# A change to a kernel

A Trainium2 kernel in Tile for eight cores. Each change is traced through the code before it is run; then its result is given, and at the end why.

## The inputs

From the reference program:

~~~python
kernel_name = 'mk_prb_d2_jaxref_r8_f3952d'
~~~

The reference program's inputs, by name, type and shape, before any split over the cores:

~~~text
L0_attn_x: bfloat16 [16, 512, 128]
L0_attn_Wq: bfloat16 [128, 128]
L0_attn_bq: bfloat16 [128]
L0_attn_Wk: bfloat16 [128, 128]
L0_attn_bk: bfloat16 [128]
L0_attn_Wv: bfloat16 [128, 128]
L0_attn_bv: bfloat16 [128]
L0_attn_Wo: bfloat16 [128, 128]
L0_attn_bo: bfloat16 [128]
L0_attn_R: bfloat16 [8, 8]
L0_ffn_rms_w: bfloat16 [128]
L0_ffn_gate_w: bfloat16 [8, 128]
L0_ffn_W1: bfloat16 [8, 128, 512]
L0_ffn_b1: bfloat16 [8, 512]
L0_ffn_W2: bfloat16 [8, 512, 128]
L0_ffn_b2: bfloat16 [8, 128]
L1_attn_W_DQ: bfloat16 [64, 8]
L1_attn_W_UQ: bfloat16 [8, 64]
L1_attn_W_DKV: bfloat16 [128, 8]
L1_attn_W_UKV: bfloat16 [16, 128]
L1_attn_W_QR: bfloat16 [64, 8]
L1_attn_W_KR: bfloat16 [64, 8]
L1_attn_W_O: bfloat16 [8, 8]
L1_attn_q_norm_w: bfloat16 [8]
L1_attn_k_norm_w: bfloat16 [8]
L1_ffn_centroids: bfloat16 [8, 128]
L1_ffn_w1: bfloat16 [8, 128, 512]
L1_ffn_b1: bfloat16 [8, 512]
L1_ffn_w2: bfloat16 [8, 512, 128]
L1_ffn_b2: bfloat16 [8, 128]
L1_ffn_gamma: bfloat16 [8, 128]
L1_ffn_beta: bfloat16 [8, 128]
~~~

## The kernel

This version passes the check below.

~~~python
from concourse import bass, mybir
F32 = mybir.dt.float32
BF = mybir.dt.bfloat16
F16 = mybir.dt.float16
I32 = mybir.dt.int32
U32 = mybir.dt.uint32
AF = mybir.ActivationFunctionType
ALU = mybir.AluOpType
AX = mybir.AxisListType
def input_shard_spec():
    return {"L0_attn_x": (("core_a", "core_b", "hbm"), None, None)}
def kernel(tc, ins, outs):
    nc = tc.nc
    out = outs[0]
    V, S, G, T = nc.vector, nc.scalar, nc.gpsimd, nc.tensor
    with (
        tc.sbuf_pool(name="const", bufs=1) as cp,
        tc.sbuf_pool(name="work", bufs=2) as wp,
        tc.psum_pool(name="ps", bufs=2) as pp,
        tc.tile_pool(name="dr", bufs=1, space=bass.MemoryType.DRAM) as dp,
    ):
        def pa(dt=F32):
            return pp.tile([128, 2, 512], dt, tag="A", name="psA", bufs=2)
        def pb(dt=F32):
            return pp.tile([128, 512], dt, tag="B", name="psB", bufs=2)
        def pc(dt=F32, shape=(128, 512)):
            return pp.tile(list(shape), dt, tag="C", name="psC", bufs=2)
        def ct(shape, dt, name):
            return cp.tile(shape, dt, name=name)
        NT = 15
        NS = NT * 128
        x = ct([128, 8, 128], BF, "x")
        for b in range(2):
            nc.sync.dma_start(out=x[:, 4 * b : 4 * b + 4, :], in_=ins["L0_attn_x"][b].rearrange("(t p) d -> p t d", p=128))
        gate = ct([8, 128], BF, "gate")
        nc.scalar.dma_start(out=gate[:], in_=ins["L0_ffn_gate_w"][:, :])
        rmsw8 = ct([8, 128], BF, "rmsw8")
        nc.scalar.dma_start(out=rmsw8[:], in_=ins["L0_ffn_rms_w"][None, :].broadcast_to([8, 128]))
        Wqkvo = ct([128, 4, 128], BF, "Wqkvo")
        for i, n in enumerate(("Wq", "Wk", "Wv", "Wo")):
            nc.scalar.dma_start(out=Wqkvo[:, i, :], in_=ins["L0_attn_" + n][:, :])
        Rrep = ct([128, 8], BF, "Rrep")
        for h in range(16):
            nc.gpsimd.dma_start(out=Rrep[8 * h : 8 * h + 8, :], in_=ins["L0_attn_R"][:, :])
        bqkv = ct([3, 128], BF, "bqkv")
        for i, n in enumerate(("bq", "bk", "bv")):
            nc.scalar.dma_start(out=bqkv[i : i + 1, :], in_=ins["L0_attn_" + n][None, :])
        b2r = ct([8, 2, 128], BF, "b2r")
        nc.scalar.dma_start(out=b2r[:, 0, :], in_=ins["L0_ffn_b2"][:, :])
        nc.scalar.dma_start(out=b2r[:, 1, :], in_=ins["L1_ffn_b2"][:, :])
        bor = ct([1, 128], BF, "bor")
        nc.scalar.dma_start(out=bor[:], in_=ins["L0_attn_bo"][None, :])
        b1r = ct([8, 2, 512], BF, "b1r")
        nc.scalar.dma_start(out=b1r[:, 0, :], in_=ins["L0_ffn_b1"][:, :])
        nc.scalar.dma_start(out=b1r[:, 1, :], in_=ins["L1_ffn_b1"][:, :])
        W1 = [ct([128, 8, 512], BF, f"W1_{l}") for l in range(2)]
        W2 = [ct([128, 8, 4, 128], BF, f"W2_{l}") for l in range(2)]
        for l, (n1, n2) in enumerate((("L0_ffn_W1", "L0_ffn_W2"), ("L1_ffn_w1", "L1_ffn_w2"))):
            for e in range(0, 8, 2):
                nc.sync.dma_start(out=W1[l][:, e : e + 2, :], in_=ins[n1][e : e + 2].rearrange("e d f -> d e f"))
                for ee in (e, e + 1):
                    nc.sync.dma_start(out=W2[l][:, ee, :, :], in_=ins[n2][ee].rearrange("(c f) d -> f c d", f=128))
        wdq = ct([64, 8], BF, "wdq")
        nc.gpsimd.dma_start(out=wdq[:], in_=ins["L1_attn_W_DQ"][:, :])
        wuq = ct([8, 64], BF, "wuq")
        nc.gpsimd.dma_start(out=wuq[:], in_=ins["L1_attn_W_UQ"][:, :])
        wdkv = ct([128, 8], BF, "wdkv")
        nc.gpsimd.dma_start(out=wdkv[:], in_=ins["L1_attn_W_DKV"][:, :])
        wukv = ct([16, 128], BF, "wukv")
        nc.gpsimd.dma_start(out=wukv[:], in_=ins["L1_attn_W_UKV"][:, :])
        wukvv = ct([8, 128], BF, "wukvv")
        nc.gpsimd.dma_start(out=wukvv[:], in_=ins["L1_attn_W_UKV"][8:16, :])
        wqr = ct([64, 8], BF, "wqr")
        nc.gpsimd.dma_start(out=wqr[:], in_=ins["L1_attn_W_QR"][:, :])
        wkr = ct([64, 8], BF, "wkr")
        nc.gpsimd.dma_start(out=wkr[:], in_=ins["L1_attn_W_KR"][:, :])
        wo8 = ct([8, 8], BF, "wo8")
        nc.gpsimd.dma_start(out=wo8[:], in_=ins["L1_attn_W_O"][:, :])
        nw = ct([128, 2, 8], BF, "nw")
        nc.gpsimd.dma_start(out=nw[:, 0, :], in_=ins["L1_attn_q_norm_w"][None, :].broadcast_to([128, 8]))
        nc.gpsimd.dma_start(out=nw[:, 1, :], in_=ins["L1_attn_k_norm_w"][None, :].broadcast_to([128, 8]))
        cent = ct([8, 128], BF, "cent")
        nc.gpsimd.dma_start(out=cent[:], in_=ins["L1_ffn_centroids"][:, :])
        gb = ct([8, 2, 128], BF, "gb")
        nc.gpsimd.dma_start(out=gb[:, 0, :], in_=ins["L1_ffn_gamma"][:, :])
        nc.gpsimd.dma_start(out=gb[:, 1, :], in_=ins["L1_ffn_beta"][:, :])
        S.preload_act_table_set("natural_log_exp_and_others")
        idf = ct([128, 128], F32, "idf")
        V.memset(idf[:], 1.0)
        G.affine_select(idf[:], idf[:], pattern=[[1, 128]], compare_op=ALU.is_equal, fill=0.0, base=0, channel_multiplier=-1)
        idb = ct([128, 128], BF, "idb")
        V.tensor_copy(idb[:], idf[:])
        idh = ct([128, 128], F16, "idh")
        V.tensor_copy(idh[:], idf[:])
        oneb = ct([128, 128], BF, "oneb")
        V.memset(oneb[:], 1.0)
        oneh = ct([128, 128], F16, "oneh")
        V.memset(oneh[:], 1.0)
        lt = ct([128, 128], BF, "lt")
        G.affine_select(lt[:], oneb[:], pattern=[[1, 128]], compare_op=ALU.is_gt, fill=0.0, base=0, channel_multiplier=-1)
        epsc = ct([128, 5], F32, "epsc")
        for i, v in enumerate((1e-5, 1e-6, 1.1920929e-07, 1e-8, 0.0)):
            V.memset(epsc[:, i : i + 1], v)
        rev = ct([128, 8], F32, "rev")
        G.iota(rev[:], pattern=[[-1, 8]], base=8, channel_multiplier=0, allow_small_or_imprecise_dtypes=True)
        t128 = ct([128, NT], F32, "t128")
        G.iota(t128[:], pattern=[[128, NT]], base=0, channel_multiplier=0, allow_small_or_imprecise_dtypes=True)
        pidx = ct([128, 1], F32, "pidx")
        G.iota(pidx[:], pattern=[[0, 1]], base=0, channel_multiplier=1, allow_small_or_imprecise_dtypes=True)
        slot = ct([128, NT], F32, "slot")
        G.iota(slot[:], pattern=[[128, NT]], base=0, channel_multiplier=1, allow_small_or_imprecise_dtypes=True)
        iorow = ct([128, NS], F16, "iorow")
        G.iota(iorow[:], pattern=[[1, NS]], base=0, channel_multiplier=0, allow_small_or_imprecise_dtypes=True)
        bmask = ct([128, 16], F32, "bmask")
        V.memset(bmask[:], 1.0)
        G.affine_select(bmask[:], bmask[:], pattern=[[-8, 16]], compare_op=ALU.is_ge, fill=0.0, base=0, channel_multiplier=1)
        G.affine_select(bmask[:], bmask[:], pattern=[[8, 16]], compare_op=ALU.is_ge, fill=0.0, base=7, channel_multiplier=-1)
        def rsqrt(dst, src, eps_i, scale=1.0):
            S.activation(dst, src, AF.Ln, bias=epsc[:, eps_i : eps_i + 1], scale=scale)
            S.activation(dst, dst, AF.Exp, scale=-0.5)
        def ln_stats(src, n, eps2):
            st = wp.tile([128, n, 6], F32, tag="st", name="st")
            mv = wp.tile([128, n, 2], F32, tag="mv", name="mv")
            for t in range(n):
                V.bn_stats(st[:, t, :], src[:, t, :])
                V.bn_aggr(mv[:, t, :], st[:, t, :])
            rs = wp.tile([128, n], F32, tag="rs", name="rs")
            rsqrt(rs[:], mv[:, :, 1], 0)
            vn = wp.tile([128, n], F32, tag="vn", name="vn")
            V.tensor_tensor(vn[:], rs[:], rs[:], op=ALU.mult)
            V.tensor_tensor(vn[:], vn[:], mv[:, :, 1], op=ALU.mult)
            rx = wp.tile([128, n], F32, tag="rx", name="rx")
            rsqrt(rx[:], vn[:], eps2)
            V.tensor_tensor(rx[:], rx[:], rs[:], op=ALU.mult)
            return mv, rs, rx
        gf = ct([8, 128], F32, "gf")
        V.tensor_tensor(gf[:], gate[:], rmsw8[:], op=ALU.mult)
        gm = ct([8, 1], F32, "gm")
        V.reduce_sum(gm[:], gf[:], axis=AX.X)
        V.tensor_scalar(gm[:], gm[:], 1.0 / 128.0, None, op0=ALU.mult)
        V.tensor_scalar(gf[:], gf[:], gm[:, 0:1], None, op0=ALU.subtract)
        ghl = ct([128, 2, 8], BF, "ghl")
        pg = pc()
        T.matmul(pg[:, 0:8], lhsT=gf[:], rhs=idf[0:8, 0:8], start=True, stop=True)
        V.tensor_copy(ghl[:, 0, :], pg[:, 0:8])
        V.tensor_tensor(ghl[:, 1, :], pg[:, 0:8], ghl[:, 0, :], op=ALU.subtract)
        xT = ct([128, 1024], BF, "xT")
        for b in range(2):
            pt = pc(BF, (128, 1024))
            for t in range(4):
                T.transpose(pt[:, 128 * t : 128 * t + 128], x[:, 4 * b + t, :], idb[:])
            S.copy(xT[:, 512 * b : 512 * b + 512], pt[:, 0:512])
        mv0, rs0, rx0 = ln_stats(x, 8, 1)
        pg = pc()
        for t in range(8):
            T.matmul(pg[:, 8 * t : 8 * t + 8], lhsT=xT[:, 128 * t : 128 * t + 128], rhs=ghl[:, 0, :], start=True, stop=False)
            T.matmul(pg[:, 8 * t : 8 * t + 8], lhsT=xT[:, 128 * t : 128 * t + 128], rhs=ghl[:, 1, :], start=False, stop=True)
        lg0 = ct([128, 8, 8], F32, "lg0")
        V.tensor_tensor(lg0[:], pg[:, 0:64].rearrange("p (t e) -> p t e", e=8), rx0[:].unsqueeze(2).broadcast_to([128, 8, 8]), op=ALU.mult)
        def route(lg, nm):
            def r(shape, dt, k):
                return cp.tile(shape, dt, name=f"r{nm}_{k}")
            mx = r([128, 8], F32, "mx")
            V.reduce_max(mx[:], lg[:], axis=AX.X)
            bc = lambda a: a.unsqueeze(2).broadcast_to([128, 8, 8])
            rv = rev[:].unsqueeze(1).broadcast_to([128, 8, 8])
            f = r([128, 8, 8], F32, "f")
            V.tensor_tensor(f[:], lg[:], bc(mx[:]), op=ALU.is_ge)
            V.tensor_tensor(f[:], f[:], rv, op=ALU.mult)
            ix = r([128, 8], F32, "ix")
            V.reduce_max(ix[:], f[:], axis=AX.X)
            oh = r([128, 8, 8], BF, "oh")
            V.tensor_tensor(oh[:], rv, bc(ix[:]), op=ALU.is_equal)
            ohf = oh[:].rearrange("p t e -> p (t e)")
            pr = pc()
            T.matmul(pr[:, 0:64], lhsT=lt[:], rhs=ohf, start=True, stop=True)
            for k in range(1, 8):
                T.matmul(pr[:, 8 * k : 64], lhsT=oneb[:], rhs=ohf[:, 0 : 64 - 8 * k], start=False, stop=True, skip_group_check=True)
            pn = pc()
            for k in range(8):
                T.matmul(pn[:, 0:8], lhsT=oneb[:], rhs=oh[:, k, :], start=(k == 0), stop=(k == 7))
            ni = r([128, 8], I32, "ni")
            V.tensor_scalar(ni[:], pn[:, 0:8], 127.0, None, op0=ALU.add)
            V.tensor_scalar(ni[:], ni[:], 7, 7, op0=ALU.logical_shift_right, op1=ALU.logical_shift_left)
            pad = r([128, 8], F32, "pad")
            V.tensor_copy(pad[:], ni[:])
            end = r([128, 8], F32, "end")
            zr = r([128, 8], F32, "zr")
            V.memset(zr[:], 0.0)
            V.tensor_tensor_scan(end[:], pad[:], zr[:], 0.0, op0=ALU.add, op1=ALU.add)
            stt = r([128, 8], F32, "stt")
            V.tensor_tensor(stt[:], end[:], pad[:], op=ALU.subtract)
            V.tensor_tensor(f[:], pr[:, 0:64].rearrange("p (t e) -> p t e", e=8), stt[:].unsqueeze(1).broadcast_to([128, 8, 8]), op=ALU.add)
            V.tensor_tensor(f[:], f[:], oh[:], op=ALU.mult)
            dest = r([128, 8], F32, "dest")
            V.reduce_sum(dest[:], f[:], axis=AX.X)
            cmp_ = r([128, NT, 8], F32, "cmp")
            V.tensor_tensor(cmp_[:], end[:].unsqueeze(1).broadcast_to([128, NT, 8]), t128[:].unsqueeze(2).broadcast_to([128, NT, 8]), op=ALU.is_le)
            et = r([128, NT], F32, "et")
            V.reduce_sum(et[:], cmp_[:], axis=AX.X)
            V.tensor_scalar(et[:], et[:], 7.0, None, op0=ALU.min)
            eo = r([128, NT], I32, "eo")
            V.tensor_scalar(eo[:], et[:], 512.0, None, op0=ALU.mult)
            ot = r([8, NT], BF, "ot")
            V.tensor_scalar(ot[:], et[0:8, :], pidx[0:8, 0:1], None, op0=ALU.is_equal)
            return mx, oh, dest, eo, ot
        mx0, oh0, dest0, eo0, ot0 = route(lg0, 0)
        def bias_cols(lhs_of, ot, nm):
            pbx = pc()
            for c in range(4):
                T.matmul(pbx[:, NT * c : NT * c + NT], lhsT=lhs_of(c), rhs=ot[:], start=True, stop=True)
            bsel = ct([128, 4, NT], F32, nm)
            V.tensor_copy(bsel[:].rearrange("p c t -> p (c t)"), pbx[:, 0 : 4 * NT])
            return bsel
        xr = ct([128, 8, 128], F16, "xr")
        for t in range(8):
            V.tensor_scalar(xr[:, t, :], x[:, t, :], mv0[:, t, 0:1], rx0[:, t : t + 1], op0=ALU.subtract, op1=ALU.mult)
        rwT = ct([128, 1], F32, "rwT")
        pt = pc(BF, (128, 1024))
        T.transpose(pt[:, 0:8], rmsw8[:], idb[0:8, 0:8])
        V.tensor_copy(rwT[:], pt[:, 0:1])
        xgT = ct([128, NS], F16, "xgT")
        for k in range(0, NS, 512):
            n = min(512, NS - k)
            pgx = pc()
            P = wp.tile([128, 5120], F16, tag="PT", name="P")[:, 0:4096].rearrange("p (t s) -> p t s", t=8)
            for t in range(8):
                V.tensor_scalar(P[:, t, 0:n], iorow[:, k : k + n], dest0[:, t : t + 1], None, op0=ALU.is_equal)
            for t in range(8):
                T.matmul(pgx[:, 0:n], lhsT=xr[:, t, :], rhs=P[:, t, 0:n], start=(t == 0), stop=(t == 7))
            S.mul(xgT[:, k : k + n], pgx[:, 0:n], rwT[:, 0:1])
        dg = wp.tile([128, 5120], F16, tag="PT", name="dg")[:, 0:1024].rearrange("p (t s) -> p t s", t=8)
        for t in range(8):
            V.tensor_scalar(dg[:, t, :], idh[:], dest0[:, t : t + 1], None, op0=ALU.mult)
        drow = ct([128, 1024], F16, "drow")
        for b in range(2):
            pd = pc()
            T.matmul(pd[:], lhsT=oneh[:], rhs=dg[:, 4 * b : 4 * b + 4, :].rearrange("p t d -> p (t d)"), start=True, stop=True)
            S.copy(drow[:, 512 * b : 512 * b + 512], pd[:])
        bsel0 = bias_cols(lambda c: b1r[:, 0, 128 * c : 128 * c + 128], ot0, "bsel0")
        ex = ct([128, 8, 8], F32, "ex")
        V.tensor_tensor(ex[:], lg0[:], mx0[:].unsqueeze(2).broadcast_to([128, 8, 8]), op=ALU.subtract)
        S.activation(ex[:], ex[:], AF.Exp)
        sc = ct([128, 8], F32, "sc")
        V.reduce_sum(sc[:], ex[:], axis=AX.X)
        V.reciprocal(sc[:], sc[:])
        RI = ct([128, 2, 128], F32, "RI")
        S.mul(RI[:, 0, :], idf[:], 0.25)
        Rs = ct([128, 8], F32, "Rs")
        S.mul(Rs[:], Rrep[:], 8.0 ** -0.5)
        V.tensor_tensor(
            RI[:, 1, :].rearrange("p (h m) -> p h m", h=16),
            Rs[:].unsqueeze(1).broadcast_to([128, 16, 8]),
            bmask[:].unsqueeze(2).broadcast_to([128, 16, 8]), op=ALU.mult)
        Wf = ct([128, 4, 128], F32, "Wf")
        V.tensor_copy(Wf[:], Wqkvo[:])
        wm = ct([128, 4], F32, "wm")
        V.reduce_sum(wm[:], Wf[:], axis=AX.X)
        V.tensor_scalar(wm[:], wm[:], 1.0 / 128.0, None, op0=ALU.mult)
        for i in range(3):
            V.tensor_scalar(Wf[:, i, :], Wf[:, i, :], wm[:, i : i + 1], None, op0=ALU.subtract)
        NW = 640
        Whi = ct([128, NW], BF, "Whi")
        Wlo = ct([128, NW], BF, "Wlo")
        WoT = ct([128, 128], F32, "WoT")
        p1 = pb()
        for i in range(2):
            for j in range(2):
                T.matmul(p1[:, (j * 2 + i) * 128 : (j * 2 + i) * 128 + 128], lhsT=Wf[:, i, :], rhs=RI[:, j, :], start=True, stop=True)
        p2 = pb()
        T.matmul(p2[:, 0:128], lhsT=Wf[:, 2, :], rhs=idf[:], start=True, stop=True)
        T.matmul(p2[:, 128:256], lhsT=Wf[:, 3, :], rhs=idf[:], start=True, stop=True)
        S.copy(Whi[:, 0:512], p1[:])
        V.tensor_tensor(Wlo[:, 0:512], p1[:], Whi[:, 0:512], op=ALU.subtract)
        S.copy(Whi[:, 512:640], p2[:, 0:128])
        V.tensor_tensor(Wlo[:, 512:640], p2[:, 0:128], Whi[:, 512:640], op=ALU.subtract)
        S.copy(WoT[:], p2[:, 128:256])
        bqf = ct([3, 128], F32, "bqf")
        V.tensor_copy(bqf[:], bqkv[:])
        pq = pc()
        T.transpose(pq[:, 0:3], bqf[:], idf[0:3, 0:3])
        bcol = ct([128, 3], F32, "bcol")
        V.tensor_copy(bcol[:], pq[:, 0:3])
        bb = ct([128, 3, 128], F32, "bb")
        for i in range(3):
            V.tensor_copy(bb[:, i, :], bcol[:, i : i + 1].broadcast_to([128, 128]))
        bias = ct([128, NW], F32, "bias")
        p1 = pb()
        p2 = pb()
        for i in range(2):
            for j in range(2):
                T.matmul(p1[:, (j * 2 + i) * 128 : (j * 2 + i) * 128 + 128], lhsT=bb[:, i, :], rhs=RI[:, j, :], start=True, stop=True)
        T.matmul(p2[:, 0:128], lhsT=bb[:, 2, :], rhs=idf[:], start=True, stop=True)
        S.copy(bias[:, 0:512], p1[:])
        S.copy(bias[:, 512:640], p2[:, 0:128])
        x1 = ct([128, 8, 128], F32, "x1")
        for b in range(2):
            qk = wp.tile([128, 4, 512], F32, tag="qk", name="qk", bufs=1)
            vv = wp.tile([128, 4, 128], F32, tag="vv", name="vv", bufs=1)
            pvx = pb()
            for t in range(4):
                tt = 4 * b + t
                p1 = pa()
                xt = xT[:, 128 * tt : 128 * tt + 128]
                T.matmul(p1[:, 0, :], lhsT=xt, rhs=Whi[:, 0:512], start=True, stop=False)
                T.matmul(p1[:, 0, :], lhsT=xt, rhs=Wlo[:, 0:512], start=False, stop=True)
                T.matmul(p1[:, 1, 0:128], lhsT=xt, rhs=Whi[:, 512:640], start=True, stop=False)
                T.matmul(p1[:, 1, 0:128], lhsT=xt, rhs=Wlo[:, 512:640], start=False, stop=True)
                V.scalar_tensor_tensor(qk[:, t, :], p1[:, 0, :], rs0[:, tt : tt + 1], bias[:, 0:512], op0=ALU.mult, op1=ALU.add)
                V.scalar_tensor_tensor(vv[:, t, :], p1[:, 1, 0:128], rs0[:, tt : tt + 1], bias[:, 512:640], op0=ALU.mult, op1=ALU.add)
            sq = wp.tile([128, 4, 256], F32, tag="sq", name="sq", bufs=1)
            S.activation(sq[:], qk[:, :, 0:256], AF.Square)
            ss = wp.tile([128, 4, 32], F32, tag="ss", name="ss")
            V.reduce_sum(ss[:], sq[:].rearrange("p t (h d) -> p t h d", d=8), axis=AX.X)
            for t in range(4):
                G.tensor_tensor(
                    qk[:, t, 256:512].rearrange("p (h d) -> p h d", d=8), qk[:, t, 256:512].rearrange("p (h d) -> p h d", d=8),
                    ss[:, t, :].unsqueeze(2).broadcast_to([128, 32, 8]), op=ALU.subtract)
            phi = wp.tile([128, 4, 256], F32, tag="phi", name="phi", bufs=1)
            S.activation(phi[:], qk[:, :, 256:512], AF.Exp)
            z = wp.tile([128, 4, 16], F32, tag="z", name="z")
            V.reduce_sum(z[:], phi[:, :, 0:128].rearrange("p t (h d) -> p t h d", d=8), axis=AX.X)
            V.tensor_scalar(z[:], z[:], 1e-8, None, op0=ALU.add)
            V.reciprocal(z[:], z[:])
            for t in range(4):
                G.tensor_tensor(
                    phi[:, t, 0:128].rearrange("p (h d) -> p h d", d=8), phi[:, t, 0:128].rearrange("p (h d) -> p h d", d=8),
                    z[:, t, :].unsqueeze(2).broadcast_to([128, 16, 8]), op=ALU.mult)
            pk = pc()
            for t in range(4):
                T.matmul(pk[:, 0:128], lhsT=vv[:, t, :], rhs=phi[:, t, 128:256], start=(t == 0), stop=(t == 3))
            kvT = wp.tile([128, 128], F32, tag="kvT", name="kvT")
            V.tensor_tensor(kvT[:].rearrange("p (h d) -> p h d", d=8), pk[:, 0:128].rearrange("p (h d) -> p h d", d=8),
                            bmask[:].unsqueeze(2).broadcast_to([128, 16, 8]), op=ALU.mult)
            pk = pc()
            T.matmul(pk[:, 0:128], lhsT=kvT[:], rhs=WoT[:], start=True, stop=True)
            kvo = wp.tile([128, 128], F32, tag="kvo", name="kvo")
            S.copy(kvo[:], pk[:, 0:128])
            pt = pc()
            for t in range(4):
                T.transpose(pt[:, 128 * t : 128 * t + 128], phi[:, t, 0:128], idf[:])
            phT = wp.tile([128, 512], F32, tag="phT", name="phT", bufs=1)
            S.copy(phT[:], pt[:])
            po = pb()
            for t in range(4):
                T.matmul(po[:, 128 * t : 128 * t + 128], lhsT=phT[:, 128 * t : 128 * t + 128], rhs=kvo[:], start=True, stop=False)
                T.matmul(po[:, 128 * t : 128 * t + 128], lhsT=oneb[0:1, :], rhs=bor[:], start=False, stop=True)
            V.tensor_tensor(x1[:, 4 * b : 4 * b + 4, :].rearrange("p t d -> p (t d)"), po[:], x[:, 4 * b : 4 * b + 4, :].rearrange("p t d -> p (t d)"), op=ALU.add)
        def mlp(rhs_x, w1f, w2f, eo, ot, bsel, b2l, func, tau, upool, ypool):
            e = T.value_load(eo[0:1, tau : tau + 1], min_val=0, max_val=7 * 512)
            p = upool()
            h = wp.tile([128, 512], F16, tag="h", name="h", bufs=3)
            for c in range(4):
                T.matmul(p[:, 128 * c : 128 * c + 128], lhsT=w1f[:, bass.ds(e + c * 128, 128)], rhs=rhs_x, start=True, stop=True)
            for c in range(4):
                S.activation(h[:, 128 * c : 128 * c + 128], p[:, 128 * c : 128 * c + 128], func, bias=bsel[:, c, tau : tau + 1])
            q = ypool()
            T.matmul(q[:, 0:128], lhsT=ot[:, tau : tau + 1].broadcast_to([8, 128]), rhs=b2l, start=True, stop=False)
            for c in range(4):
                T.matmul(q[:, 0:128], lhsT=h[:, 128 * c : 128 * c + 128], rhs=w2f[:, bass.ds(e + c * 128, 128)], start=False, stop=(c == 3))
            return q
        w1f0 = W1[0][:].rearrange("p e f -> p (e f)")
        w2f0 = W2[0][:].rearrange("p e c d -> p (e c d)")
        yps = pa()
        for tau in range(NT):
            q = mlp(xgT[:, 128 * tau : 128 * tau + 128], w1f0, w2f0, eo0, ot0, bsel0, b2r[:, 0, :], AF.Silu, tau, pb, pc)
            y = wp.tile([128, 128], F16, tag="y", name="y", bufs=3)
            V.tensor_copy(y[:], q[:, 0:128])
            P2 = wp.tile([128, 1024], F16, tag="P2", name="P2", bufs=3)
            V.tensor_scalar(P2[:], drow[:], slot[:, tau : tau + 1], None, op0=ALU.is_equal)
            for t in range(8):
                T.matmul(yps[:, t // 4, 128 * (t % 4) : 128 * (t % 4) + 128], lhsT=P2[:, 128 * t : 128 * t + 128], rhs=y[:],
                         start=(tau == 0 and t % 4 == 0), stop=(tau == NT - 1), skip_group_check=True)
        for t in range(8):
            V.scalar_tensor_tensor(x1[:, t, :], yps[:, t // 4, 128 * (t % 4) : 128 * (t % 4) + 128], sc[:, t : t + 1], x1[:, t, :], op0=ALU.mult, op1=ALU.add)
        zero_b = ct([128, 128], BF, "zero_b")
        V.memset(zero_b[:], 0.0)
        mqk = ct([128, 128], BF, "mqk")
        G.affine_select(mqk[:], zero_b[:], pattern=[[-1, 128]], compare_op=ALU.is_ge, fill=-1.0e9, base=0, channel_multiplier=1)
        mkq = ct([128, 128], BF, "mkq")
        G.affine_select(mkq[:], zero_b[:], pattern=[[1, 128]], compare_op=ALU.is_ge, fill=-1.0e9, base=0, channel_multiplier=-1)
        cT = ct([128, 8], F32, "cT")
        wuqT = ct([64, 8], BF, "wuqT")
        wukvT = ct([128, 16], BF, "wukvT")
        woT8 = ct([8, 8], BF, "woT8")
        pt = pc(BF, (128, 1024))
        T.transpose(pt[:, 64:72], cent[:], idb[0:8, 0:8])
        T.transpose(pt[0:64, 96:104], wuq[:], idb[0:8, 0:8])
        T.transpose(pt[:, 104:120], wukv[:], idb[0:16, 0:16])
        T.transpose(pt[0:8, 120:128], wo8[:], idb[0:8, 0:8])
        V.tensor_copy(cT[:], pt[:, 64:72])
        V.tensor_copy(wuqT[:], pt[0:64, 96:104])
        V.tensor_copy(wukvT[:], pt[:, 104:120])
        V.tensor_copy(woT8[:], pt[0:8, 120:128])
        BW = ct([128, 4, 128], F32, "BW")
        pu = pc()
        T.matmul(pu[:, 0:8], lhsT=wukvv[:], rhs=woT8[:], start=True, stop=True)
        u2 = ct([128, 8], F32, "u2")
        V.tensor_copy(u2[:], pu[:, 0:8])
        dqr = ct([64, 16, 8], BF, "dqr")
        V.tensor_copy(dqr[:], wdq[:].unsqueeze(1).broadcast_to([64, 16, 8]))
        krr = ct([64, 16, 8], BF, "krr")
        V.tensor_copy(krr[:], wkr[:].unsqueeze(1).broadcast_to([64, 16, 8]))
        dkvr = ct([128, 16, 8], BF, "dkvr")
        V.tensor_copy(dkvr[:], wdkv[:].unsqueeze(1).broadcast_to([128, 16, 8]))
        dkvf = ct([128, 16, 8], F32, "dkvf")
        V.tensor_copy(dkvf[:], wdkv[:].unsqueeze(1).broadcast_to([128, 16, 8]))
        pw = pc()
        T.matmul(pw[:, 0:8], lhsT=dqr[:].rearrange("p h d -> p (h d)"), rhs=wuqT[:], start=True, stop=True)
        T.matmul(pw[:, 8:16], lhsT=dkvr[:].rearrange("p h d -> p (h d)"), rhs=wukvT[:, 0:8], start=True, stop=True)
        T.matmul(pw[:, 16:24], lhsT=krr[:].rearrange("p h d -> p (h d)"), rhs=wqr[:], start=True, stop=True)
        T.matmul(pw[:, 24:32], lhsT=dkvf[:].rearrange("p h d -> p (h d)"), rhs=u2[:], start=True, stop=True)
        rep = ct([128, 4, 8], F32, "rep")
        V.tensor_copy(rep[:].rearrange("p a b -> p (a b)"), pw[:, 0:32])
        nws = ct([128, 2, 8], F32, "nws")
        V.tensor_scalar(nws[:, 0, :], nw[:, 0, :], 8.0 ** -0.5, None, op0=ALU.mult)
        V.tensor_tensor(nws[:, 1, :], nws[:, 0, :], nw[:, 1, :], op=ALU.mult)
        V.tensor_tensor(rep[:, 2, :], rep[:, 2, :], nws[:, 0, :], op=ALU.mult)
        for i in range(4):
            V.tensor_tensor(
                BW[:, i, :].rearrange("p (h m) -> p h m", h=16),
                rep[:, i, :].unsqueeze(1).broadcast_to([128, 16, 8]),
                bmask[:].unsqueeze(2).broadcast_to([128, 16, 8]), op=ALU.mult)
        KT = [ct([128, 4, 512], F16, f"KT{b}") for b in range(2)]
        QT = [ct([128, 4, 512], F16, f"QT{b}") for b in range(2)]
        VV = [ct([128, 4, 16, 9], F16, f"VV{b}") for b in range(2)]
        for b in range(2):
            V.memset(VV[b][:, :, :, 8:9], 1.0)
            for j in range(4):
                nc.scalar.dma_start(out=KT[b][32 * j + 8 : 32 * j + 9, :, :].rearrange("p a b -> p (a b)"), in_=oneh[0:16, :])
        xs = dp.tile([NS, 128], F16, name="xs")
        ys = dp.tile([NS, 128], F16, name="ys")
        zz = ct([128, 128], F16, "zz")
        V.memset(zz[:], 0.0)
        nc.gpsimd.dma_start(out=xs[:, :].rearrange("(t p) d -> p t d", p=128), in_=zz[:].unsqueeze(1).broadcast_to([128, NT, 128]))
        mv1, rs1, rx1 = ln_stats(x1, 8, 0)
        xn = ct([128, 8, 128], F32, "xn")
        xh = ct([128, 8, 128], F16, "xh")
        acc = ct([128, 8, 128], F32, "acc")
        xnT = ct([128, 1024], F32, "xnT")
        lg1 = ct([128, 8, 8], F32, "lg1")
        pg = pb()
        for b in range(2):
            for t in range(4 * b, 4 * b + 4):
                V.tensor_scalar(xn[:, t, :], x1[:, t, :], mv1[:, t, 0:1], rs1[:, t : t + 1], op0=ALU.subtract, op1=ALU.mult)
            pt = pc()
            for t in range(4):
                T.transpose(pt[:, 128 * t : 128 * t + 128], xn[:, 4 * b + t, :], idf[:])
            S.copy(xnT[:, 512 * b : 512 * b + 512], pt[:])
            for t in range(4 * b, 4 * b + 4):
                T.matmul(pg[:, 8 * t : 8 * t + 8], lhsT=xnT[:, 128 * t : 128 * t + 128], rhs=cT[:], start=True, stop=True)
        V.tensor_copy(lg1[:].rearrange("p t e -> p (t e)"), pg[:, 0:64])
        for t in range(8):
            V.tensor_scalar(xh[:, t, :], x1[:, t, :], mv1[:, t, 0:1], rx1[:, t : t + 1], op0=ALU.subtract, op1=ALU.mult)
        for b in range(2):
            sl = slice(4 * b, 4 * b + 4)
            G.tensor_tensor(acc[:, sl, :], x1[:, sl, :], xn[:, sl, :], op=ALU.add)
        def qkv(b):
            Q16 = wp.tile([128, 4, 128], F16, tag="Q16", name="Q16")
            K16 = wp.tile([128, 4, 128], F16, tag="K16", name="K16")
            sq = wp.tile([128, 4, 256], F32, tag="sq", name="sq1", bufs=1)
            ss = wp.tile([128, 4, 32], F32, tag="ss1", name="ss1")
            kt = wp.tile([128, 4, 128], F32, tag="kt", name="kt")
            for u in range(2):
                pj = pa()
                for t in range(2):
                    tt = 4 * b + 2 * u + t
                    T.matmul(pj[:, t, :], lhsT=xnT[:, 128 * tt : 128 * tt + 128], rhs=BW[:].rearrange("p a b -> p (a b)"), start=True, stop=True)
                us = slice(2 * u, 2 * u + 2)
                S.activation(sq[:, us, :], pj[:, :, 0:256], AF.Square)
                V.reduce_sum(ss[:, us, :], sq[:, us, :].rearrange("p t (h d) -> p t h d", d=8), axis=AX.X)
                r = wp.tile([128, 2, 32], F32, tag="r1", name="r1")
                rsqrt(r[:], ss[:, us, :], 2, scale=0.125)
                hd = lambda a: a.rearrange("p t (h d) -> p t h d", d=8)
                for t in range(2):
                    hd1 = lambda a: a.rearrange("p (h d) -> p h d", d=8)
                    V.tensor_tensor(hd1(Q16[:, 2 * u + t, :]), hd1(pj[:, t, 0:128]), r[:, t, 0:16].unsqueeze(2).broadcast_to([128, 16, 8]), op=ALU.mult)
                    V.tensor_tensor(hd1(kt[:, 2 * u + t, :]), hd1(pj[:, t, 128:256]), r[:, t, 16:32].unsqueeze(2).broadcast_to([128, 16, 8]), op=ALU.mult)
                    G.tensor_tensor(hd1(kt[:, 2 * u + t, :]), hd1(kt[:, 2 * u + t, :]), nws[:, 1, :].unsqueeze(1).broadcast_to([128, 16, 8]), op=ALU.mult)
                    S.copy(VV[b][:, 2 * u + t, :, 0:8], hd1(pj[:, t, 384:512]))
                V.tensor_tensor(K16[:, us, :], pj[:, :, 256:384], kt[:, us, :], op=ALU.add)
            for src, dst, nm in ((Q16, QT[b], "q"), (K16, KT[b], "k")):
                pt = pc(F16, (128, 1024))
                for t in range(4):
                    T.transpose(pt[:, 128 * t : 128 * t + 128], src[:, t, :], idh[:])
                dn = wp.tile([128, 512], F16, tag="dn" + nm, name="dn")
                V.tensor_copy(dn[:], pt[:, 0:512])
                for h in range(16):
                    g, j = h // 4, h % 4
                    (nc.sync if nm == "q" else nc.scalar).dma_start(out=dst[32 * j : 32 * j + 8, g, :], in_=dn[8 * h : 8 * h + 8, :])
        qkv(0)
        mx1, oh1, dest1, eo1, ot1 = route(lg1, 1)
        dsti = ct([128, 8], U32, "dsti")
        V.tensor_copy(dsti[:], dest1[:])
        for t in range(8):
            nc.gpsimd.indirect_dma_start(out=xs[:, :], out_offset=bass.IndirectOffsetOnAxis(ap=dsti[:, t : t + 1], axis=0), in_=xh[:, t, :], in_offset=None)
        al = ct([128, 8], F32, "al")
        S.activation(al[:], mx1[:], AF.Exp, scale=-1.0)
        V.tensor_scalar(al[:], al[:], 1.0, None, op0=ALU.add)
        V.reciprocal(al[:], al[:])
        bsel1 = bias_cols(lambda c: b1r[:, 1, 128 * c : 128 * c + 128], ot1, "bsel1")
        gsel = ct([128, 2, NT], F32, "gsel")
        pgs = pc()
        for i in range(2):
            T.matmul(pgs[:, NT * i : NT * i + NT], lhsT=gb[:, i, :], rhs=ot1[:], start=True, stop=True)
        V.tensor_copy(gsel[:].rearrange("p c t -> p (c t)"), pgs[:, 0 : 2 * NT])
        qkv(1)
        xg1 = ct([128, NT, 128], F16, "xg1")
        nc.sync.dma_start(out=xg1[:], in_=xs[:, :].rearrange("(t p) d -> p t d", p=128))
        w1f1 = W1[1][:].rearrange("p e f -> p (e f)")
        w2f1 = W2[1][:].rearrange("p e c d -> p (e c d)")
        y1 = ct([128, NT, 128], F16, "y1")
        def mlp1(tau):
            pt = pc(F16, (128, 1024))
            T.transpose(pt[:, 0:128], xg1[:, tau, :], idh[:])
            xt = wp.tile([128, 128], F16, tag="xt1", name="xt1", bufs=3)
            V.tensor_scalar(xt[:], pt[:, 0:128], gsel[:, 0, tau : tau + 1], gsel[:, 1, tau : tau + 1], op0=ALU.mult, op1=ALU.add)
            q = mlp(xt[:], w1f1, w2f1, eo1, ot1, bsel1, b2r[:, 1, :], AF.Relu, tau, pc, pc)
            S.copy(y1[:, tau, :], q[:, 0:128])
        def attn(b, g):
            nm = wp.tile([128, 4, 4], F16, tag="nm", name="nm")
            for qb in range(4):
                for j in range(4):
                    s1 = pb()
                    n = 128 * (qb + 1)
                    T.matmul(s1[:, 0:n], lhsT=QT[b][32 * j : 32 * j + 8, g, 128 * qb : 128 * qb + 128], rhs=KT[b][32 * j : 32 * j + 8, g, 0:n], start=True, stop=True)
                    T.matmul(s1[:, n - 128 : n], lhsT=idb[:], rhs=mqk[:], start=False, stop=True, skip_group_check=True)
                    V.tensor_reduce(nm[:, qb, j : j + 1], s1[:, 0:n], axis=AX.X, op=ALU.max, negate=True)
            pt = pc(F16, (128, 1024))
            for qb in range(4):
                T.transpose(pt[0:4, 128 * qb : 128 * qb + 128], nm[:, qb, :], idh[:])
            mT = wp.tile([4, 512], F16, tag="mT", name="mT")
            S.copy(mT[:], pt[0:4, 0:512])
            for j in range(4):
                nc.sync.dma_start(out=QT[b][32 * j + 8 : 32 * j + 9, g, :], in_=mT[j : j + 1, :])
            PT = wp.tile([128, 5120], F16, tag="PT", name="PT")[:].rearrange("p (j s) -> p j s", j=4)
            off = (0, 512, 896, 1152)
            for kb in range(4):
                n = 512 - 128 * kb
                for j2 in range(2):
                    s2 = pa()
                    for jj in range(2):
                        j = 2 * j2 + jj
                        T.matmul(s2[:, jj, 0:n], lhsT=KT[b][32 * j : 32 * j + 9, g, 128 * kb : 128 * kb + 128], rhs=QT[b][32 * j : 32 * j + 9, g, 128 * kb : 512], start=True, stop=True)
                    for jj in range(2):
                        T.matmul(s2[:, jj, 0:128], lhsT=idb[:], rhs=mkq[:], start=False, stop=True, skip_group_check=True)
                    S.activation(PT[:, 2 * j2 : 2 * j2 + 2, off[kb] : off[kb] + n], s2[:, :, 0:n], AF.Exp)
            pv = pc()
            for qb in range(4):
                for j in range(4):
                    o = (qb * 4 + j) * 9
                    for kb in range(qb + 1):
                        T.matmul(pv[:, o : o + 9], lhsT=PT[:, j, off[kb] + 128 * (qb - kb) : off[kb] + 128 * (qb - kb) + 128], rhs=VV[b][:, kb, 4 * g + j, :], start=(kb == 0), stop=(kb == qb))
            pvv = pv[:, 0:144].rearrange("p (a d) -> p a d", d=9)
            rl = wp.tile([128, 16], F32, tag="rl", name="rl")
            V.reciprocal(rl[:], pvv[:, :, 8])
            at = wp.tile([128, 16, 8], F32, tag="at", name="at")
            V.tensor_tensor(at[:], pvv[:, :, 0:8], rl[:].unsqueeze(2).broadcast_to([128, 16, 8]), op=ALU.mult)
            ac = acc[:, 4 * b : 4 * b + 4, 32 * g : 32 * g + 32]
            G.tensor_tensor(ac, ac, at[:].rearrange("p (t j) d -> p t (j d)", t=4), op=ALU.add)
        tau = 0
        for i in range(8):
            attn(i // 4, i % 4)
            if i >= 1:
                for _ in range(4):
                    if tau < NT:
                        mlp1(tau)
                        tau += 1
            if tau == NT:
                tau += 1
                nc.sync.dma_start(out=ys[:, :].rearrange("(t p) d -> p t d", p=128), in_=y1[:])
                yg = ct([128, 8, 128], F16, "yg")
                for t in range(8):
                    nc.gpsimd.indirect_dma_start(out=yg[:, t, :], out_offset=None, in_=ys[:, :], in_offset=bass.IndirectOffsetOnAxis(ap=dsti[:, t : t + 1], axis=0))
        for b in range(2):
            ob = wp.tile([128, 4, 128], BF, tag="ob", name="ob")
            for t in range(4):
                V.scalar_tensor_tensor(ob[:, t, :], yg[:, 4 * b + t, :], al[:, 4 * b + t : 4 * b + t + 1], acc[:, 4 * b + t, :], op0=ALU.mult, op1=ALU.add)
            every = wp.tile([128, 8, 512], BF, tag="qk", name="every", bufs=1)
            with tc.collective(replica_groups=[list(range(8))], shared_outs=[every[:]], sems=1) as cc:
                (recv,) = cc.sems
                cc.remote_dma_broadcast_einops(every[:], ob[:].rearrange("p t d -> p (t d)"), remote_sem=recv, repeat="R p f -> S p R f")
                cc.wait_inc(recv, 16, acquire=[every[:]])
            for r in range(8):
                nc.sync.dma_start(out=out[2 * r + b].rearrange("(t p) d -> p t d", p=128), in_=every[:, r].rearrange("p (t d) -> p t d", t=4))
~~~

## The check

Each version is built for the chip and then run in the instruction-level simulator with its race detector on. The run must end, and the outputs must be finite and agree with the reference within bounds. A version can fail by a data race, a semaphore race, a deadlock, NaN or inf, wrong values, a read of memory that it has not written, or a refusal by the build. The simulator fills memory that was never written with NaN and refuses most reads of bytes that still belong to an earlier tile. Tile gives a tile its slot at its first write; tiles of one tag take their slots in the order in which the code first writes them, while other ready work may be reordered; a deadlock over slots is found when the kernel is built.

## Change 1, to the kernel above

~~~diff
--- before.py
+++ after.py
@@ -20,9 +20,9 @@
         tc.tile_pool(name="dr", bufs=1, space=bass.MemoryType.DRAM) as dp,
     ):
         def pa(dt=F32):
-            return pp.tile([128, 2, 512], dt, tag="A", name="psA", bufs=2)
+            return pp.tile([128, 2, 512], dt, tag="A", name="psA", bufs=3)
         def pb(dt=F32):
-            return pp.tile([128, 512], dt, tag="B", name="psB", bufs=2)
+            return pa(dt)[:, 0, :]
         def pc(dt=F32, shape=(128, 512)):
             return pp.tile(list(shape), dt, tag="C", name="psC", bufs=2)
         def ct(shape, dt, name):
@@ -297,7 +297,6 @@
         for b in range(2):
             qk = wp.tile([128, 4, 512], F32, tag="qk", name="qk", bufs=1)
             vv = wp.tile([128, 4, 128], F32, tag="vv", name="vv", bufs=1)
-            pvx = pb()
             for t in range(4):
                 tt = 4 * b + t
                 p1 = pa()
@@ -392,7 +391,7 @@
         V.tensor_copy(wuqT[:], pt[0:64, 96:104])
         V.tensor_copy(wukvT[:], pt[:, 104:120])
         V.tensor_copy(woT8[:], pt[0:8, 120:128])
-        BW = ct([128, 4, 128], F32, "BW")
+        BW = ct([128, 4, 128], F16, "BW")
         pu = pc()
         T.matmul(pu[:, 0:8], lhsT=wukvv[:], rhs=woT8[:], start=True, stop=True)
         u2 = ct([128, 8], F32, "u2")
@@ -415,19 +414,22 @@
         nws = ct([128, 2, 8], F32, "nws")
         V.tensor_scalar(nws[:, 0, :], nw[:, 0, :], 8.0 ** -0.5, None, op0=ALU.mult)
         V.tensor_tensor(nws[:, 1, :], nws[:, 0, :], nw[:, 1, :], op=ALU.mult)
+        nwb = ct([128, 2, 16, 8], F16, "nwb")
+        V.tensor_copy(nwb[:], nws[:, 1, :].unsqueeze(1).unsqueeze(1).broadcast_to([128, 2, 16, 8]))
         V.tensor_tensor(rep[:, 2, :], rep[:, 2, :], nws[:, 0, :], op=ALU.mult)
         for i in range(4):
             V.tensor_tensor(
                 BW[:, i, :].rearrange("p (h m) -> p h m", h=16),
                 rep[:, i, :].unsqueeze(1).broadcast_to([128, 16, 8]),
                 bmask[:].unsqueeze(2).broadcast_to([128, 16, 8]), op=ALU.mult)
-        KT = [ct([128, 4, 512], F16, f"KT{b}") for b in range(2)]
-        QT = [ct([128, 4, 512], F16, f"QT{b}") for b in range(2)]
         VV = [ct([128, 4, 16, 9], F16, f"VV{b}") for b in range(2)]
+        QP = [ct([128, 4, 16, 32], F16, f"QP{b}") for b in range(2)]
+        KP = [ct([128, 4, 16, 32], F16, f"KP{b}") for b in range(2)]
         for b in range(2):
             V.memset(VV[b][:, :, :, 8:9], 1.0)
-            for j in range(4):
-                nc.scalar.dma_start(out=KT[b][32 * j + 8 : 32 * j + 9, :, :].rearrange("p a b -> p (a b)"), in_=oneh[0:16, :])
+            G.memset(QP[b][:], 0.0)
+            G.memset(KP[b][:], 0.0)
+            V.memset(KP[b][:, :, :, 0:1], 1.0)
         xs = dp.tile([NS, 128], F16, name="xs")
         ys = dp.tile([NS, 128], F16, name="ys")
         zz = ct([128, 128], F16, "zz")
@@ -438,6 +440,7 @@
         xh = ct([128, 8, 128], F16, "xh")
         acc = ct([128, 8, 128], F32, "acc")
         xnT = ct([128, 1024], F32, "xnT")
+        xnTh = ct([128, 1024], F16, "xnTh")
         lg1 = ct([128, 8, 8], F32, "lg1")
         pg = pb()
         for b in range(2):
@@ -447,6 +450,7 @@
             for t in range(4):
                 T.transpose(pt[:, 128 * t : 128 * t + 128], xn[:, 4 * b + t, :], idf[:])
             S.copy(xnT[:, 512 * b : 512 * b + 512], pt[:])
+            V.tensor_copy(xnTh[:, 512 * b : 512 * b + 512], pt[:])
             for t in range(4 * b, 4 * b + 4):
                 T.matmul(pg[:, 8 * t : 8 * t + 8], lhsT=xnT[:, 128 * t : 128 * t + 128], rhs=cT[:], start=True, stop=True)
         V.tensor_copy(lg1[:].rearrange("p t e -> p (t e)"), pg[:, 0:64])
@@ -455,39 +459,35 @@
         for b in range(2):
             sl = slice(4 * b, 4 * b + 4)
             G.tensor_tensor(acc[:, sl, :], x1[:, sl, :], xn[:, sl, :], op=ALU.add)
+        QK = [[ct([128, 1024], F16, f"QK{b}{g}") for g in range(4)] for b in range(2)]
         def qkv(b):
-            Q16 = wp.tile([128, 4, 128], F16, tag="Q16", name="Q16")
-            K16 = wp.tile([128, 4, 128], F16, tag="K16", name="K16")
             sq = wp.tile([128, 4, 256], F32, tag="sq", name="sq1", bufs=1)
             ss = wp.tile([128, 4, 32], F32, tag="ss1", name="ss1")
-            kt = wp.tile([128, 4, 128], F32, tag="kt", name="kt")
+            hd = lambda a: a.rearrange("p t (h d) -> p t h d", d=8)
             for u in range(2):
                 pj = pa()
                 for t in range(2):
                     tt = 4 * b + 2 * u + t
-                    T.matmul(pj[:, t, :], lhsT=xnT[:, 128 * tt : 128 * tt + 128], rhs=BW[:].rearrange("p a b -> p (a b)"), start=True, stop=True)
+                    T.matmul(pj[:, t, :], lhsT=xnTh[:, 128 * tt : 128 * tt + 128], rhs=BW[:].rearrange("p a b -> p (a b)"), start=True, stop=True)
                 us = slice(2 * u, 2 * u + 2)
                 S.activation(sq[:, us, :], pj[:, :, 0:256], AF.Square)
-                V.reduce_sum(ss[:, us, :], sq[:, us, :].rearrange("p t (h d) -> p t h d", d=8), axis=AX.X)
+                V.reduce_sum(ss[:, us, :], hd(sq[:, us, :]), axis=AX.X)
                 r = wp.tile([128, 2, 32], F32, tag="r1", name="r1")
                 rsqrt(r[:], ss[:, us, :], 2, scale=0.125)
-                hd = lambda a: a.rearrange("p t (h d) -> p t h d", d=8)
-                for t in range(2):
-                    hd1 = lambda a: a.rearrange("p (h d) -> p h d", d=8)
-                    V.tensor_tensor(hd1(Q16[:, 2 * u + t, :]), hd1(pj[:, t, 0:128]), r[:, t, 0:16].unsqueeze(2).broadcast_to([128, 16, 8]), op=ALU.mult)
-                    V.tensor_tensor(hd1(kt[:, 2 * u + t, :]), hd1(pj[:, t, 128:256]), r[:, t, 16:32].unsqueeze(2).broadcast_to([128, 16, 8]), op=ALU.mult)
-                    G.tensor_tensor(hd1(kt[:, 2 * u + t, :]), hd1(kt[:, 2 * u + t, :]), nws[:, 1, :].unsqueeze(1).broadcast_to([128, 16, 8]), op=ALU.mult)
-                    S.copy(VV[b][:, 2 * u + t, :, 0:8], hd1(pj[:, t, 384:512]))
-                V.tensor_tensor(K16[:, us, :], pj[:, :, 256:384], kt[:, us, :], op=ALU.add)
-            for src, dst, nm in ((Q16, QT[b], "q"), (K16, KT[b], "k")):
+                S.copy(KP[b][:, us, :, 9:17], hd(pj[:, :, 256:384]))
+                S.copy(VV[b][:, us, :, 0:8], hd(pj[:, :, 384:512]))
+                V.tensor_tensor(QP[b][:, us, :, 9:17], hd(pj[:, :, 0:128]), r[:, :, 0:16].unsqueeze(3).broadcast_to([128, 2, 16, 8]), op=ALU.mult)
+                V.tensor_tensor(KP[b][:, us, :, 1:9], hd(pj[:, :, 128:256]), r[:, :, 16:32].unsqueeze(3).broadcast_to([128, 2, 16, 8]), op=ALU.mult)
+                G.tensor_tensor(QP[b][:, us, :, 1:9], QP[b][:, us, :, 9:17], nwb[:], op=ALU.mult)
+            for g in range(4):
                 pt = pc(F16, (128, 1024))
-                for t in range(4):
-                    T.transpose(pt[:, 128 * t : 128 * t + 128], src[:, t, :], idh[:])
-                dn = wp.tile([128, 512], F16, tag="dn" + nm, name="dn")
-                V.tensor_copy(dn[:], pt[:, 0:512])
-                for h in range(16):
-                    g, j = h // 4, h % 4
-                    (nc.sync if nm == "q" else nc.scalar).dma_start(out=dst[32 * j : 32 * j + 8, g, :], in_=dn[8 * h : 8 * h + 8, :])
+                for i, src in enumerate((QP[b], KP[b])):
+                    for t in range(4):
+                        T.transpose(pt[:, 512 * i + 128 * t : 512 * i + 128 * t + 128], src[:, t, 4 * g : 4 * g + 4, :].rearrange("p j d -> p (j d)"), idh[:])
+                if g % 2 == 0:
+                    S.copy(QK[b][g][:], pt[:])
+                else:
+                    V.tensor_copy(QK[b][g][:], pt[:])
         qkv(0)
         mx1, oh1, dest1, eo1, ot1 = route(lg1, 1)
         dsti = ct([128, 8], U32, "dsti")
@@ -517,34 +517,75 @@
             V.tensor_scalar(xt[:], pt[:, 0:128], gsel[:, 0, tau : tau + 1], gsel[:, 1, tau : tau + 1], op0=ALU.mult, op1=ALU.add)
             q = mlp(xt[:], w1f1, w2f1, eo1, ot1, bsel1, b2r[:, 1, :], AF.Relu, tau, pc, pc)
             S.copy(y1[:, tau, :], q[:, 0:128])
-        def attn(b, g):
-            nm = wp.tile([128, 4, 4], F16, tag="nm", name="nm")
-            for qb in range(4):
-                for j in range(4):
-                    s1 = pb()
-                    n = 128 * (qb + 1)
-                    T.matmul(s1[:, 0:n], lhsT=QT[b][32 * j : 32 * j + 8, g, 128 * qb : 128 * qb + 128], rhs=KT[b][32 * j : 32 * j + 8, g, 0:n], start=True, stop=True)
-                    T.matmul(s1[:, n - 128 : n], lhsT=idb[:], rhs=mqk[:], start=False, stop=True, skip_group_check=True)
-                    V.tensor_reduce(nm[:, qb, j : j + 1], s1[:, 0:n], axis=AX.X, op=ALU.max, negate=True)
-            pt = pc(F16, (128, 1024))
-            for qb in range(4):
-                T.transpose(pt[0:4, 128 * qb : 128 * qb + 128], nm[:, qb, :], idh[:])
-            mT = wp.tile([4, 512], F16, tag="mT", name="mT")
-            S.copy(mT[:], pt[0:4, 0:512])
-            for j in range(4):
-                nc.sync.dma_start(out=QT[b][32 * j + 8 : 32 * j + 9, g, :], in_=mT[j : j + 1, :])
-            PT = wp.tile([128, 5120], F16, tag="PT", name="PT")[:].rearrange("p (j s) -> p j s", j=4)
-            off = (0, 512, 896, 1152)
-            for kb in range(4):
-                n = 512 - 128 * kb
-                for j2 in range(2):
-                    s2 = pa()
+        off = (0, 512, 896, 1152)
+        mm2 = lambda m: m[:].unsqueeze(1).broadcast_to([128, 2, 128])
+        def rows(b, g, j, is_k, c0, n):
+            return QK[b][g][32 * j : 32 * j + 32, 512 * is_k + c0 : 512 * is_k + c0 + n]
+        def p1units(b, g0):
+            def narrow(qb, j2):
+                n = 128 * (qb + 1)
+                s1 = pa()
+                for gg in range(2):
                     for jj in range(2):
                         j = 2 * j2 + jj
-                        T.matmul(s2[:, jj, 0:n], lhsT=KT[b][32 * j : 32 * j + 9, g, 128 * kb : 128 * kb + 128], rhs=QT[b][32 * j : 32 * j + 9, g, 128 * kb : 512], start=True, stop=True)
+                        T.matmul(s1[:, jj, 256 * gg : 256 * gg + n], lhsT=rows(b, g0 + gg, j, 0, 128 * qb, 128), rhs=rows(b, g0 + gg, j, 1, 0, n), start=True, stop=True)
+                s1 = s1[:].rearrange("p j (g n) -> p j g n", g=2)
+                for jj in range(2):
+                    T.matmul(s1[:, jj, :, n - 128 : n], lhsT=idb[:], rhs=mm2(mqk), start=False, stop=True, skip_group_check=True)
+                o = QP[b][:, qb, 4 * g0 : 4 * g0 + 8, 0].rearrange("p (g j) -> p j g", g=2)[:, 2 * j2 : 2 * j2 + 2, :]
+                V.tensor_reduce(o, s1[:, :, :, 0:n], axis=AX.X, op=ALU.max, negate=True)
+            def wide(qb, gg, j2):
+                n = 128 * (qb + 1)
+                g = g0 + gg
+                s1 = pa()
+                for jj in range(2):
+                    j = 2 * j2 + jj
+                    T.matmul(s1[:, jj, 0:n], lhsT=rows(b, g, j, 0, 128 * qb, 128), rhs=rows(b, g, j, 1, 0, n), start=True, stop=True)
+                for jj in range(2):
+                    T.matmul(s1[:, jj, n - 128 : n], lhsT=idb[:], rhs=mqk[:], start=False, stop=True, skip_group_check=True)
+                V.tensor_reduce(QP[b][:, qb, 4 * g + 2 * j2 : 4 * g + 2 * j2 + 2, 0], s1[:, :, 0:n], axis=AX.X, op=ALU.max, negate=True)
+            u = [lambda qb=qb, j2=j2: narrow(qb, j2) for qb in range(2) for j2 in range(2)]
+            u += [lambda qb=qb, gg=gg, j2=j2: wide(qb, gg, j2) for gg in range(2) for qb in (2, 3) for j2 in range(2)]
+            return u
+        def shift(b, g):
+            pt = pc(F16, (128, 1024))
+            for t in range(4):
+                T.transpose(pt[:, 128 * t : 128 * t + 128], QP[b][:, t, 4 * g : 4 * g + 4, :].rearrange("p j d -> p (j d)"), idh[:])
+            qm = wp.tile([128, 512], F16, tag="qm", name="qm", bufs=4)
+            S.copy(qm[:], pt[:, 0:512])
+            PT = wp.tile([128, 5120], F16, tag="PT", name="PT")[:].rearrange("p (j s) -> p j s", j=4)
+            return qm, PT
+        def p2units(b, g0, st):
+            def wide(kb, gg, j2):
+                n = 512 - 128 * kb
+                g = g0 + gg
+                qm, PT = st[gg]
+                s2 = pa()
+                for jj in range(2):
+                    j = 2 * j2 + jj
+                    T.matmul(s2[:, jj, 0:n], lhsT=rows(b, g, j, 1, 128 * kb, 128), rhs=qm[32 * j : 32 * j + 32, 128 * kb : 512], start=True, stop=True)
+                for jj in range(2):
+                    T.matmul(s2[:, jj, 0:128], lhsT=idb[:], rhs=mkq[:], start=False, stop=True, skip_group_check=True)
+                S.activation(PT[:, 2 * j2 : 2 * j2 + 2, off[kb] : off[kb] + n], s2[:, :, 0:n], AF.Exp)
+            def tail(gg, j2):
+                g = g0 + gg
+                qm, PT = st[gg]
+                s2 = pa()
+                for kb in (2, 3):
+                    n = 512 - 128 * kb
+                    o = 256 * (kb - 2)
                     for jj in range(2):
-                        T.matmul(s2[:, jj, 0:128], lhsT=idb[:], rhs=mkq[:], start=False, stop=True, skip_group_check=True)
-                    S.activation(PT[:, 2 * j2 : 2 * j2 + 2, off[kb] : off[kb] + n], s2[:, :, 0:n], AF.Exp)
+                        j = 2 * j2 + jj
+                        T.matmul(s2[:, jj, o : o + n], lhsT=rows(b, g, j, 1, 128 * kb, 128), rhs=qm[32 * j : 32 * j + 32, 128 * kb : 512], start=True, stop=True)
+                for jj in range(2):
+                    T.matmul(s2[:, jj, :].rearrange("p (a n) -> p a n", a=2)[:, :, 0:128], lhsT=idb[:], rhs=mm2(mkq), start=False, stop=True, skip_group_check=True)
+                S.activation(PT[:, 2 * j2 : 2 * j2 + 2, off[2] : off[2] + 384], s2[:, :, 0:384], AF.Exp)
+            u = []
+            for gg in range(2):
+                u += [lambda kb=kb, gg=gg, j2=j2: wide(kb, gg, j2) for kb in (0, 1) for j2 in range(2)]
+                u += [lambda gg=gg, j2=j2: tail(gg, j2) for j2 in range(2)]
+            return u
+        def pvs(b, g, PT):
             pv = pc()
             for qb in range(4):
                 for j in range(4):
@@ -559,13 +600,26 @@
             ac = acc[:, 4 * b : 4 * b + 4, 32 * g : 32 * g + 32]
             G.tensor_tensor(ac, ac, at[:].rearrange("p (t j) d -> p t (j d)", t=4), op=ALU.add)
         tau = 0
-        for i in range(8):
-            attn(i // 4, i % 4)
-            if i >= 1:
-                for _ in range(4):
-                    if tau < NT:
-                        mlp1(tau)
-                        tau += 1
+        pairs = [(b, g) for b in range(2) for g in (0, 2)]
+        for f in p1units(*pairs[0]):
+            f()
+        shifts = lambda b, g0: [shift(b, g0), shift(b, g0 + 1)]
+        cur = shifts(*pairs[0])
+        for i in range(4):
+            b, g0 = pairs[i]
+            a = p2units(b, g0, cur)
+            n = p1units(*pairs[i + 1]) if i < 3 else [lambda: None] * 12
+            for k in range(12):
+                n[k]()
+                a[k]()
+                if k == 5:
+                    pvs(b, g0, cur[0][1])
+                if k % 2 == 1 and (i, k) > (0, 6) and tau < NT:
+                    mlp1(tau)
+                    tau += 1
+            nxt = shifts(*pairs[i + 1]) if i < 3 else None
+            pvs(b, g0 + 1, cur[1][1])
+            cur = nxt
             if tau == NT:
                 tau += 1
                 nc.sync.dma_start(out=ys[:, :].rearrange("(t p) d -> p t d", p=128), in_=y1[:])
~~~

### Trace

1. The diff, in order:
 - `pa` goes to bufs=3; `pb` returns `pa(dt)[:, 0, :]`, so tag B vanishes.
 - `pvx` is removed.
 - `BW` becomes F16; `nwb` is new.
 - `KT`/`QT` and their ones-row DMAs give way to `QP`/`KP` [128,4,16,32] with memsets.
 - `xnTh`, an F16 copy of `xnT`, is new.
 - `qkv` writes `QP`, `KP` and `VV`, then transposes into `QK[b][g]` [128,1024].
 - `attn` splits into `p1units` (row maxima), `shift` (`qm`, `PT`), `p2units` (exponentials) and `pvs`.
 - The main loop interleaves the next pair's `n[k]`, this pair's `a[k]`, and `mlp1`.

2. PSUM space. Tag A is 4 KiB per partition, two banks, times 3 = 6 banks. Tag C is one bank times 2. The total is 8 of 8, so it fits.

3. Can slots of A deadlock in layer 0? `yps` holds one slot for all 15 trips. At tau=0 `p` is written first, then `yps`; each later `p` is released after its four activations. Two slots remain for `p`. In the weight setup, `p1` and `p2` are live together, two of three. `pvx` was never written. In code order, `pg = pb()` in the second norm coexists only with C tiles. No cycle appears.

4. `QP`/`KP` layout per head:
 - Row 0 is the shift in Q (0 at first) and 1.0 in K.
 - Rows 1:9 are Q times `nwb` in Q, and normed k in K.
 - Rows 9:17 are Q in Q, and `pj[:, :, 256:384]` in K.
 - Rows 17:32 are zero.

 The product is q·(nws k) + q·kr − m, which equals the old q·(kt·nws + kr) with the shift. The G memset covers all rows before the V memset and the engine writes, and tracked dependencies order them. Every byte of the 32-row operands is therefore written.

5. Operand legality. `V.tensor_tensor` on [128,2,16,8] has three free dims; the base code's reductions use the same depth. One input is PSUM and the other (`r`) is SBUF, within the one-PSUM-input rule. G reads only `QP` and `nwb`, both SBUF. `pt` in F16 with 1024 columns is 2 KiB, one bank, and the transposes write even, unit-step runs. F16 by F16 matmul replaces F32 in the projection; rounding near 1e-3 is small.

6. `p1units` narrow, qb=0, j2=0, n=128. The first matmuls are issued with `start=True, stop=True`:
 - gg=0: bank 0 columns 0:128, then bank 1 columns 0:128.
 - gg=1: bank 0 columns 256:384, then bank 1 columns 256:384.

 Next comes `T.matmul(s1[:, jj, :, n - 128 : n], lhsT=idb[:], rhs=mm2(mqk), start=False, ...)`, covering columns 0:128 and 256:384 of each bank. Do the written bits of 0:128 still stand? The Trainium skill's PSUM page states that a first matmul clears the bits of the whole 2 KiB bank over the quadrants written. It also states that a matmul without that flag overwrites where the bit is clear. The gg=1 matmul covers all four quadrants of bank jj, so the bits of columns 0:128 are cleared although their data stay. The mask then overwrites the gg=0 scores with 0 or −1e9, while gg=1 accumulates properly.

7. The consequence there: for gg=0 and qb=0 the maximum becomes 0, and for qb=1 it is the larger of 0 and the earlier block's scores. This is only the shift, and a softmax does not depend on its shift unless the exponential overflows F16 or underflows. For normed q and k of 8 dims that looks unlikely, though weights are not printed. This place alone probably leaves the result finite and right.

8. `p2units` tail, one trip. kb=2: n=256, o=0, columns 0:256 of banks 0 and 1. kb=3: n=128, o=256, columns 256:384. All have `start=True`. The kb=3 matmul clears the bank's bits, including those of columns 0:256. Then `rearrange("p (a n) -> p a n", a=2)[:, :, 0:128]` addresses columns 0:128 and 256:384 with `start=False`. Columns 256:384 add. Columns 0:128, the diagonal block of kb=2, are overwritten by `mkq`: 0 where allowed, −1e9 elsewhere. Columns 128:256 (keys of block 2, queries of block 3) receive no mask and keep their scores.

9. What does the activation make of it? `S.activation(PT[..., off[2] : off[2] + 384], s2[:, :, 0:384], AF.Exp)` gives exp(0)=1 for each allowed pair of block 2, in place of exp(s−m). Queries 256:384 then weigh their own block's keys by 1 and blocks 0 and 1 by exp(s−m) ≤ about 1. The denominator from column 8 of `VV` uses the same weights, so the answer is finite but is a different average. Every head, both batches and every core are hit; unlike step 7, nothing normalises it away. The base code shows the bank-wide rule in `yps`, whose start flag is set only for `t % 4 == 0`.

10. `p2units` wide puts one scores matmul per bank before its mask, as does `p1units` wide. Those bits stand, so those places close. In all units, row tile j differs only between the two banks jj, so different 32-row tiles do not share a bank before the full-height mask matmul.

11. `PT` has bufs=2. `nxt = shifts(...)` calls `tile()` before `pvs(b, g0 + 1, ...)`, but the first write of the next `PT` is `a[0]` of the next trip, after that read in code. The next pair's first PT takes the slot released by `pvs` at k=5, and the second, written at `a[6]`, takes the one released by the trailing `pvs`. `qm` has 4 slots for two pairs. This closes without a cycle.

12. `mlp1` count: i=0 gives k=7, 9, 11 (3); i=1 gives 6, total 9; i=2 gives 6, total 15. `tau == NT` holds at the end of i=2, and `yg` is written before the output loop. `qkv(1)` precedes every unit of b=1. `rows` reaches at most partition 128 and column 1024.

13. Space: `QP`, `KP`, `QK`, `xnTh`, `qm` and `nwb` add about 38 KiB per partition; `KT`, `QT`, `Q16`, `K16`, `kt`, `dn` and smaller ones leave about 31 KiB. The growth is small.

14. Weighing: nothing above points to a race, a hang or a refusal. The tail's overwritten diagonal block is certain on every schedule, since PE writes land in program order, and it alters finite values for a quarter of the queries. The open point is only size: attention is one addend beside the residual and the normed input, and the bounds are not printed. The forecast is wrong values, with some room for a change too small to be caught.

Verdict before the run: it gives wrong values (chance of passing: 25 in 100).

### Result

The version produced NaN or inf.

~~~text
concourse.bass_interp.WorkerFailure: Worker process crashed during simulation: 1 (exit code 1), 2 (exit code 1), 3 (exit code 1), 4 (exit code 1), 5 (exit code 1), 6 (exit code 1), 7 (exit code 1), 8 (exit code 1)
Worker 1 raised bass_rust.NonfiniteError: dt.float32@psA_1731_set:[[1024, 128], [1, 1024]]_acted has 1453 nonfinite elements, 1.108551025390625%
(The other workers' errors are in this exception's `raised`, and on stderr.)
~~~

## Trying a fix

Step 6 found the fault: `narrow` loses its gg=0 scores. Likely the 1453 nonfinite elements of `psA_1731`, viewed as 128 by 1024, are kb=0 exponentials overflowing under that shift. Each bank needs one start, its first matmul's; step 8's `tail` needs the same.

~~~diff
--- before.py
+++ after.py
@@ -529,5 +529,5 @@
                     for jj in range(2):
                         j = 2 * j2 + jj
-                        T.matmul(s1[:, jj, 256 * gg : 256 * gg + n], lhsT=rows(b, g0 + gg, j, 0, 128 * qb, 128), rhs=rows(b, g0 + gg, j, 1, 0, n), start=True, stop=True)
+                        T.matmul(s1[:, jj, 256 * gg : 256 * gg + n], lhsT=rows(b, g0 + gg, j, 0, 128 * qb, 128), rhs=rows(b, g0 + gg, j, 1, 0, n), start=(gg == 0), stop=True, skip_group_check=True)
                 s1 = s1[:].rearrange("p j (g n) -> p j g n", g=2)
                 for jj in range(2):
@@ -577,5 +577,5 @@
                     for jj in range(2):
                         j = 2 * j2 + jj
-                        T.matmul(s2[:, jj, o : o + n], lhsT=rows(b, g, j, 1, 128 * kb, 128), rhs=qm[32 * j : 32 * j + 32, 128 * kb : 512], start=True, stop=True)
+                        T.matmul(s2[:, jj, o : o + n], lhsT=rows(b, g, j, 1, 128 * kb, 128), rhs=qm[32 * j : 32 * j + 32, 128 * kb : 512], start=(kb == 2), stop=True, skip_group_check=True)
                 for jj in range(2):
                     T.matmul(s2[:, jj, :].rearrange("p (a n) -> p a n", a=2)[:, :, 0:128], lhsT=idb[:], rhs=mm2(mkq), start=False, stop=True, skip_group_check=True)
~~~

The first scores matmul clears each bank, the second finds its own columns' bits clear and overwrites, and the mask then adds to both ranges. The maxima and the diagonal blocks become right, so no exponent should pass zero by more than rounding. Tiles, counts and slots are unchanged, and `yps` already uses this form. What remains is F16 rounding of `BW` and `xnTh` in scores that may be large, and any second fault hidden behind the first. Chance of passing: 85 in 100.

The patched version passed the check.

The run confirms that the nonfinite values are gone and the outputs agree with the reference; the patched version was not run on a chip. The patch cures the fault, adds no wait and gives up nothing of the change. "`narrow` loses its gg=0 scores" is too broad: with qb=1, columns 0:128 keep theirs. Both hunks ran together, so the `tail` hunk is not proven alone. No further place needs mending.

## Why change 1 failed

The deciding rule is the bank-wide clear on the skill page on PSUM, given in step 6. Before the change, each `s1` held one scores matmul and each bank of `s2` one, so no second start came between a block and its mask.

On a chip (not run) the values would be harmed too: the skill page gives the bank-wide clear as measured on trn2, with wrong numbers and no error.

The trace in hindsight. Step 7 went wrong. It closed the matter with "This is only the shift" and "that looks unlikely", and computed no bound. The product of the normalised q and k is scaled by `nws`, which comes from weights that are not printed, and the score has a further term, Q times `pj[:, :, 256:384]`, whose K side is copied without normalisation. The printed code therefore does not bound the score.

The use could have been followed: maximum 0 for qb=0 goes into `QP[b][:, qb, ..., 0]`, through `shift` into `qm`, then into `a[0]`, wide with kb=0, gg=0, which comes before every `tail` of its pair in the code. There queries 0:128 reach `AF.Exp` unshifted. An overflow there comes before the tail's finite error, so the ranking in step 14 was wrong.

Steps 8 and 9 name the second fault, the tail, soundly; it gives finite values, and the patched version does not have it, because of `start=(kb == 2)`. The 25 in the forecast leaned on that error's size.

To carry over. When a change packs two score blocks into one PSUM bank before a mask is added, check that, over the same quadrants, only the first of the matmuls that share the bank up to the mask has `start=True`. A softmax maximum damaged that way must be followed into the exponential, since the shift is what bounds its input.
